# A change to a kernel

A Trainium2 kernel in Tile for eight cores. Each change is traced through the code before it is run; then its result is given, and at the end why.

## The inputs

From the reference program:

~~~python
kernel_name = 'mk_hybrid_d1_jaxref_r4_0f58e4'
~~~

The reference program's inputs, by name, type and shape, before any split over the cores:

~~~text
L0_attn_a_x: bfloat16 [32, 512, 256]
L0_attn_a_ln1_g: bfloat16 [256]
L0_attn_a_ln1_b: bfloat16 [256]
L0_attn_a_w_qkv: bfloat16 [256, 768]
L0_attn_a_b_qkv: bfloat16 [768]
L0_attn_a_w_out: bfloat16 [256, 256]
L0_attn_a_b_out: bfloat16 [256]
L0_attn_a_ln2_g: bfloat16 [256]
L0_attn_a_ln2_b: bfloat16 [256]
L0_attn_a_w1: bfloat16 [256, 1024]
L0_attn_a_b1: bfloat16 [1024]
L0_attn_a_w2: bfloat16 [1024, 256]
L0_attn_a_b2: bfloat16 [256]
L0_attn_b_Wq: bfloat16 [256, 256]
L0_attn_b_bq: bfloat16 [256]
L0_attn_b_Wk: bfloat16 [256, 256]
L0_attn_b_bk: bfloat16 [256]
L0_attn_b_Wv: bfloat16 [256, 256]
L0_attn_b_bv: bfloat16 [256]
L0_attn_b_Wo: bfloat16 [256, 256]
L0_attn_b_bo: bfloat16 [256]
L0_ffn_expert_embeddings: bfloat16 [8, 256]
L0_ffn_first_linear: bfloat16 [8, 512, 256]
L0_ffn_second_linear: bfloat16 [8, 256, 512]
~~~

## The kernel

This version passes the check below. Parts that the changes do not touch are left out, as marked.

~~~python
import numpy as np
import ml_dtypes
from concourse import mybir
import concourse.bass as bass
from concourse.ap import dram_disjoint_views
BF = mybir.dt.bfloat16
F32 = mybir.dt.float32
U32 = mybir.dt.uint32
I32 = mybir.dt.int32
ACT = mybir.ActivationFunctionType
ALU = mybir.AluOpType
AX = mybir.AxisListType
EPS = 1e-5
G8 = [list(range(8))]
CAP = 2048.0
def input_shard_spec():
    return {}
def _consts():
    bf = ml_dtypes.bfloat16
    i = np.arange(128)
    ident = np.eye(128, dtype=np.float32).astype(bf)
    tri = (i[:, None] <= i[None, :]).astype(np.float32).astype(bf)
# ... lines 23 to 48 left out
    def g(r, k):
        return 8 * k + (r if k % 2 == 0 else 7 - r)
    gm = np.zeros((8, 48), np.float32)
    for c in range(8):
        for r in range(8):
# ... lines 54 to 57 left out
            gm[c, 40 + r] = 1.0 if g(r, 3) < g(c, 3) else 0.0
    return dict(ident=ident, tri=tri, cmask=cmask, alibi=alibi, gm=gm,
                small=np.concatenate([hma, hmb, qcb], 1))
def bc(ap, n, axis):
    v = ap.unsqueeze(axis)
    shp = list(v.shape)
    shp[axis] = n
    return v.broadcast_to(shp)
def kernel(tc, ins, outs):
    nc = tc.nc
    out = outs[0]
    I = {k[3:]: v[tuple(slice(None) for _ in v.shape)] for k, v in ins.items()}
    C = _consts()
    D = {k: nc.inline_tensor(v, "cst_" + k) for k, v in C.items()}
    pid = nc.partition_id()
    from contextlib import ExitStack
    es = ExitStack()
    with es:
        wp = es.enter_context(tc.sbuf_pool(name="wp", bufs=1))
        t1 = es.enter_context(tc.sbuf_pool(name="t1", bufs=1))
        t2 = es.enter_context(tc.sbuf_pool(name="t2", bufs=2))
        t4 = es.enter_context(tc.sbuf_pool(name="t4", bufs=4))
        mo = es.enter_context(tc.sbuf_pool(name="mo", bufs=2))
        t3 = es.enter_context(tc.sbuf_pool(name="t3", bufs=3))
        mo4 = es.enter_context(tc.sbuf_pool(name="mo4", bufs=4))
        pmm = es.enter_context(tc.psum_pool(name="pmm", bufs=2))
        psc = es.enter_context(tc.psum_pool(name="psc", bufs=2))
        pac = es.enter_context(tc.psum_pool(name="pac", bufs=1))
        ppo = es.enter_context(tc.psum_pool(name="ppo", bufs=1))
        def mmt(shape, dt=F32):
            return pmm.tile(shape, dt, name="mm", tag="mm")
        def sct():
            return psc.tile([128, 2, 512], F32, name="sc", tag="sc")
        def act_(shape, dt=F32):
            return pac.tile(shape, dt, name="ac", tag="ac")
        def pot(shape, dt=F32):
            return ppo.tile(shape, dt, name="po", tag="po")
        xin = wp.tile([128, 16, 256], BF, name="xin")
        engs = [nc.sync, nc.scalar]
        def xload(k):
            off = (pid + 8 * k) if k % 2 == 0 else (8 * k + 7 - pid)
            nc.sync.dma_start(out=xin[:, 4 * k:4 * k + 4, :],
                              in_=I["attn_a_x"][bass.ds(off, 1), :, :].rearrange("a (t p) c -> p (a t) c", p=128))
        def load(name, shape, src, eng=nc.sync, dt=BF):
            t = wp.tile(shape, dt, name=name)
            eng.dma_start(out=t[:], in_=src)
            return t
        xload(0)
        ident = load("ident", [128, 128], D["ident"][:, :], eng=nc.scalar)
        colsb = wp.tile([128, 32], BF, name="colsb")
        nc.vector.memset(colsb[:], 0.0)
        ncol = [0]
        def colload(src, n, eng=nc.scalar):
            c0 = ncol[0]
            ncol[0] += n
            eng.dma_start(out=colsb[:, c0:c0 + n], in_=src.rearrange("(k p) -> p k", p=128))
            return c0
        cols = wp.tile([128, 32], F32, name="cols")
        with nc.allow_non_contiguous_dma(reason="tiny bias columns"):
            c_g1 = colload(I["attn_a_ln1_g"], 2)
            c_b1 = colload(I["attn_a_ln1_b"], 2)
            c_qk = colload(I["attn_a_b_qkv"][0:512], 4)
            wqkv = load("wqkv", [128, 2, 768], I["attn_a_w_qkv"].rearrange("(k p) n -> p k n", p=128), eng=nc.sync)
            nc.vector.tensor_copy(cols[:, 0:8], colsb[:, 0:8])
            small = load("small", [128, 13], D["small"][:, :], dt=F32, eng=nc.scalar)
            cmask = load("cmask", [128, 512], D["cmask"][:, :], eng=nc.scalar)
            xload(1)
            xload(2)
            xload(3)
            c_g2 = colload(I["attn_a_ln2_g"], 2, nc.sync)
            c_b2 = colload(I["attn_a_ln2_b"], 2, nc.sync)
            c_f1 = colload(I["attn_a_b1"], 8, nc.sync)
            c_bq = ncol[0]
            c_bk = c_bq + 4
            for a in range(4):
                for (c0, nm) in ((c_bq, "attn_b_bq"), (c_bk, "attn_b_bk")):
                    nc.sync.dma_start(out=colsb[32 * a:32 * a + 16, c0:c0 + 4],
                                      in_=I[nm].rearrange("(g a d) -> a d g", g=4, a=4)[a])
            c_bv = c_bk + 4
            nc.sync.dma_start(out=colsb[:, c_bv:c_bv + 2], in_=I["attn_b_bv"].rearrange("(k p) -> p k", p=128))
            nc.vector.tensor_copy(cols[:, 8:32], colsb[:, 8:32])
        hmq = wp.tile([128, 8, 64], BF, name="hmq")
        nc.vector.tensor_copy(hmq[:], bc(small[:, 0:8], 64, 2))
        hma, hmb, qcb = small[:, 0:8], small[:, 8:12], small[:, 12:13]
        bva = wp.tile([128, 256], BF, name="bva")
        nc.sync.dma_start(out=bva[:], in_=bc(I["attn_a_b_qkv"][512:768], 128, 0))
        brow = wp.tile([1, 3, 256], BF, name="brow")
# ... lines 145 to 147 left out
        ones = wp.tile([128, 128], BF, name="ones")
        nc.vector.memset(ones[:], 1.0)
        wo_a = wp.tile([128, 2, 256], BF, name="wo_a")
        for par in range(2):
# ... lines 152 to 154 left out
        w2 = load("w2", [128, 8, 256], I["attn_a_w2"].rearrange("(k p) n -> p k n", p=128))
        tri = load("tri", [128, 128], D["tri"][:, :])
        embn = load("embn", [8, 256], I["ffn_expert_embeddings"][:, :])
        gmt = wp.tile([128, 48], F32, name="gmt")
        nc.sync.dma_start(out=gmt[:], in_=D["gm"][bass.ds(pid, 1), :].broadcast_to([128, 48]))
        econ = wp.tile([128, 4], F32, name="econ")
        nc.vector.memset(econ[:], 2.718281828459045)
        iot = wp.tile([128, 8], F32, name="iot")
        nc.gpsimd.iota(iot[:], pattern=[[1, 8]], base=0, channel_multiplier=0, allow_small_or_imprecise_dtypes=True)
        X = wp.tile([128, 16, 256], F32, name="X")
        W1T = wp.tile([128, 8, 2, 512], BF, name="W1T")
        W2T = wp.tile([128, 8, 4, 256], BF, name="W2T")
        embT = wp.tile([128, 2, 8], BF, name="embT")
        wqk = wp.tile([128, 2, 2, 16, 32], BF, name="wqk")
        wv_b = wp.tile([128, 2, 256], BF, name="wv_b")
        wo_b = wp.tile([128, 2, 256], BF, name="wo_b")
        kadd = wp.tile([128, 4, 512], BF, name="kadd")
        qadd = wp.tile([128, 4], F32, name="qadd")
        SA, SB = 352, 160
        NA, NB = 8 * SA, 8 * SB
        xs = [[nc.dram_tensor("moe_xs%d%d" % (i, j), [n, 256], BF, kind="Internal") for j, n in enumerate((NA, NB))] for i in range(2)]
        ys = [[nc.dram_tensor("moe_ys%d%d" % (i, j), [n, 256], BF, kind="Internal") for j, n in enumerate((NA, NB))] for i in range(2)]
        hs = [[nc.dram_tensor("moe_hs%d%d" % (i, j), [512, 256], BF, kind="Internal") for j in range(4)] for i in range(2)]
        def late_consts():
            pe_ = mmt([128, 2, 8], BF)
            for kc in range(2):
                nc.tensor.transpose(pe_[:, kc, :], embn[:, kc * 128:(kc + 1) * 128], ident[0:8, 0:8])
            nc.vector.tensor_copy(embT[:], pe_[:])
            zt = wp.tile([128, 256], BF, name="zt")
            nc.gpsimd.memset(zt[:], 0.0)
            for i in range(2):
                for j, n in enumerate((NA, NB)):
                    nc.sync.dma_start(out=xs[i][j].rearrange("(p j) c -> p j c", p=128), in_=bc(zt[:], n // 128, 1))
            yield
        def b_consts():
            nc.sync.dma_start(out=wv_b[:], in_=I["attn_b_Wv"].rearrange("(k p) n -> p k n", p=128))
            nc.sync.dma_start(out=wo_b[:], in_=I["attn_b_Wo"].rearrange("(k p) n -> p k n", p=128))
            nc.sync.dma_start(out=kadd[:], in_=D["alibi"][:, :, :])
            nc.gpsimd.memset(wqk[:], 0.0)
            for i, nm in enumerate(("Wq", "Wk")):
                ws = t2.tile([128, 2, 256], BF, name="ws", tag="yt")
                nc.sync.dma_start(out=ws[:], in_=I["attn_b_" + nm].rearrange("(k p) n -> p k n", p=128))
                for kc in range(2):
                    nc.gpsimd.tensor_copy(wqk[:, i, kc, :, 0:16], ws[:, kc, :].rearrange("p (h d) -> p h d", d=16))
                yield
            for g in range(4):
                nc.gpsimd.tensor_scalar(kadd[:, g, :], kadd[:, g, :], cols[:, c_bk + g:c_bk + g + 1], None, op0=ALU.add)
                yield
            nc.vector.tensor_scalar(qadd[:], cols[:, c_bq:c_bq + 4], qcb, None, op0=ALU.add)
            pb = act_([1, 256])
            for kc in range(2):
                nc.tensor.matmul(pb[:], colsb[:, c_bv + kc:c_bv + kc + 1], wo_b[:, kc, :], start=kc == 0, stop=False)
            nc.tensor.matmul(pb[:], ones[0:1, 0:1], brow[:, 2, :], start=False, stop=True)
            bvr = wp.tile([1, 2, 256], BF, name="bvr")
            nc.vector.tensor_copy(bvr[:, 0, :], pb[:])
            nc.vector.tensor_tensor(bvr[:, 1, :], pb[:], bvr[:, 0, :], op=ALU.subtract)
            B3.append(bvr)
            yield
        B3 = []
        def prep_expert(e):
            s1 = t2.tile([128, 4, 256], BF, name="s1", tag="xg")
            nc.sync.dma_start(out=s1[:], in_=I["ffn_first_linear"][e].rearrange("(c p) h -> p c h", p=128))
            s2 = t2.tile([128, 2, 512], BF, name="s2", tag="yt")
            nc.sync.dma_start(out=s2[:], in_=I["ffn_second_linear"][e].rearrange("(c p) i -> p c i", p=128))
            p1 = mmt([128, 2, 512], BF)
            for hc in range(2):
                for ic in range(4):
                    nc.tensor.transpose(p1[:, hc, ic * 128:(ic + 1) * 128], s1[:, ic, hc * 128:(hc + 1) * 128], ident[:])
            nc.scalar.copy(W1T[:, e], p1[:])
            yield
            p2 = mmt([128, 4, 256], BF)
            for hc in range(2):
                for ic in range(4):
                    nc.tensor.transpose(p2[:, ic, hc * 128:(hc + 1) * 128], s2[:, hc, ic * 128:(ic + 1) * 128], ident[:])
            nc.vector.tensor_copy(W2T[:, e], p2[:])
            yield
        def weave(main, n_main, *chains):
            state = [[sum(n for _, n in c), 0, (x for gen, _ in c for x in gen)] for c in chains]
            for i, _ in enumerate(main):
                for st in state:
                    want = st[0] * (i + 1) // n_main
                    while st[1] < want:
                        if next(st[2], "end") == "end":
                            st[1] = st[0]
                            break
                        st[1] += 1
            alive = [st[2] for st in state]
            while alive:
                alive = [c for c in alive if next(c, "end") != "end"]
        def run(*gens):
            for gen in gens:
                for _ in gen:
                    pass
        def stats(src4, tag):
            st = t2.tile([128, 4, 6], F32, name="st" + tag)
            mv = mo4.tile([128, 4, 2], F32, name="mv" + tag)
            for t in range(4):
                nc.vector.bn_stats(st[:, t, :], src4[:, t, :])
                nc.vector.bn_aggr(mv[:, t, :], st[:, t, :])
            return mv
        def rsq(var, tag):
            a = t2.tile([128, 4], F32, name="rs_" + tag)
            r = mo4.tile([128, 4], F32, name="rr_" + tag)
            q = t2.tile([128, 4], F32, name="rq_" + tag)
            nc.vector.tensor_scalar(a[:], var, EPS, None, op0=ALU.add)
            nc.vector.tensor_scalar(r[:].bitcast(I32), a[:].bitcast(I32), -0.5, float(0x5F3759DF), op0=ALU.mult, op1=ALU.add)
            for _ in range(2):
                nc.vector.tensor_mul(q[:], r[:], r[:])
                nc.vector.scalar_tensor_tensor(q[:], q[:], -0.5, a[:], op0=ALU.mult, op1=ALU.mult)
                nc.vector.scalar_tensor_tensor(r[:], q[:], 1.5, r[:], op0=ALU.add, op1=ALU.mult)
            return r
        def norm(src4, m, r, tag):
            h = t2.tile([128, 4, 256], BF, name="h" + tag)
            for t in range(4):
                nc.vector.tensor_scalar(h[:, t, :], src4[:, t, :], m[:, t:t + 1], r[:, t:t + 1],
                                        op0=ALU.subtract, op1=ALU.mult)
            return h
        def transT(src):
            pt = mmt([128, 2, 512], BF)
            for kc in range(2):
                for t in range(4):
                    nc.tensor.transpose(pt[:, kc, t * 128:(t + 1) * 128], src[:, t, kc * 128:(kc + 1) * 128], ident[:])
            return pt
        def scaled_T(h, gcol, bcol, tag):
            hT = t2.tile([128, 2, 512], BF, name=tag)
            pt = transT(h)
            nc.vector.tensor_scalar(hT[:, 0, :], pt[:, 0, :], cols[:, gcol:gcol + 1], cols[:, bcol:bcol + 1],
                                    op0=ALU.mult, op1=ALU.add)
            nc.scalar.activation(hT[:, 1, :], pt[:, 1, :], ACT.Identity, bias=cols[:, bcol + 1:bcol + 2],
                                 scale=cols[:, gcol + 1:gcol + 2])
            return hT
# ... lines 286 to 289 left out
        def qb_half(s, hf):
            QB = t2.tile([128, 2, 4, 8, 64], BF, name="QB", tag="QB")
            for g in range(2):
                q4 = s.qt[:, g, hf * 256:hf * 256 + 256].rearrange("p (b q) -> p b q", q=64)
                nc.vector.tensor_tensor(QB[:, g], bc(q4, 8, 2), hmq[:].unsqueeze(1).broadcast_to([128, 4, 8, 64]), op=ALU.mult)
            s.QB.append(QB)
        def pre1(k):
            s = L1[k]
            x4 = xin[:, 4 * k:4 * k + 4, :]
            s.mv = mv = stats(x4, "a1")
            s.r1 = r1 = rsq(mv[:, :, 1], "a1")
            v2 = t2.tile([128, 4], F32, name="v2")
            nc.vector.tensor_mul(v2[:], r1[:], r1[:])
            nc.vector.tensor_mul(v2[:], v2[:], mv[:, :, 1])
            r2 = rsq(v2[:], "b")
            s.rr = mo4.tile([128, 4], F32, name="rr")
            nc.vector.tensor_mul(s.rr[:], r1[:], r2[:])
            s.nmr = mo4.tile([128, 4], F32, name="nmr")
            nc.vector.scalar_tensor_tensor(s.nmr[:], mv[:, :, 0], -1.0, r1[:], op0=ALU.mult, op1=ALU.mult)
            yield
        def front1(k):
            s = L1[k]
            x4 = xin[:, 4 * k:4 * k + 4, :]
            h = norm(x4, s.mv[:, :, 0], s.rr, "a")
            yield
            hT = scaled_T(h, c_g1, c_b1, "hT")
            s.KT = KT = t2.tile([128, 2, 576], BF, name="KT")
            nc.gpsimd.memset(KT[:, :, 0:64], 0.0)
            s.qt = t2.tile([128, 2, 512], BF, name="qt1")
            s.QB = []
            yield
            for g in range(2):
                pq = mmt([128, 512])
                for kc in range(2):
                    nc.tensor.matmul(pq[:], wqkv[:, kc, g * 128:(g + 1) * 128], hT[:, kc, :], start=kc == 0, stop=kc == 1)
                nc.scalar.activation(s.qt[:, g, :], pq[:], ACT.Identity, bias=cols[:, c_qk + g:c_qk + g + 1])
                yield
                pk = mmt([128, 512])
                for kc in range(2):
                    nc.tensor.matmul(pk[:], wqkv[:, kc, 256 + g * 128:256 + (g + 1) * 128], hT[:, kc, :], start=kc == 0, stop=kc == 1)
                nc.scalar.activation(KT[:, g, 64:576], pk[:], ACT.Identity, bias=cols[:, c_qk + 2 + g:c_qk + 3 + g])
                yield
            s.VA = VA = t2.tile([128, 4, 8, 33], BF, name="VA")
            s.VS = VS = t2.tile([128, 4, 8, 33], BF, name="VS")
            nc.gpsimd.memset(VA[:, :, :, 16], 1.0)
            nc.gpsimd.memset(VS[0:64, 0], 0.0)
            nc.gpsimd.memset(VS[0:64, 0, :, 16], 1.0)
            for t in range(4):
                pv = act_([128, 256])
                for kc in range(2):
                    nc.tensor.matmul(pv[:], hT[:, kc, t * 128:(t + 1) * 128], wqkv[:, kc, 512:768], start=kc == 0, stop=kc == 1)
                pv4 = pv[:].rearrange("p (h r d) -> p r h d", r=2, d=16)
                bv4 = bva[:].rearrange("p (h r d) -> p r h d", r=2, d=16)
                nc.vector.tensor_tensor(VA[:, t, :, 0:16], pv4[:, 0], bv4[:, 0], op=ALU.add)
                nc.vector.tensor_tensor(VA[:, t, :, 17:33], pv4[:, 1], bv4[:, 1], op=ALU.add)
                yield
            nc.sync.dma_start(out=VS[64:128, :], in_=VA[0:64, :])
            nc.sync.dma_start(out=VS[0:64, 1:4], in_=VA[64:128, 0:3])
            qb_half(s, 0)
            yield
        N_F1 = 11
        def main1(k):
            s = L1[k]
            s.R = R = t2.tile([128, 8, 8, 16], BF, name="Ra")
            for b in range(8):
                if b == 2:
                    qb_half(s, 1)
                QB = s.QB[b // 4]
                S = sct()
                for g in range(2):
                    nc.tensor.matmul(S[:, g, :], ident[:], cmask[:], start=True, stop=False)
                    nc.tensor.matmul(S[:, g, :], s.KT[:, g, b * 64:b * 64 + 128], QB[:, g, b % 4].rearrange("p h q -> p (h q)"),
                                     start=False, stop=True)
                Pt = t2.tile([128, 2, 512], BF, name="Pt", tag="P")
                nc.scalar.activation(Pt[:], S[:], ACT.Exp)
                po = pot([128, 8, 33])
                V = s.VS[:, b // 2] if b % 2 == 0 else s.VA[:, b // 2]
                for hp in range(8):
                    nc.tensor.matmul(po[:, hp, :], Pt[:, hp // 4, (hp % 4) * 128:(hp % 4) * 128 + 128], V[:, hp, :], start=True, stop=True)
                rc = t2.tile([128, 8], F32, name="rca")
                nc.vector.reciprocal(rc[:], po[:, :, 16])
                nc.vector.tensor_tensor(R[0:64, b], po[0:64, :, 0:16], bc(rc[0:64], 16, 2), op=ALU.mult)
                nc.vector.tensor_tensor(R[64:128, b], po[64:128, :, 17:33], bc(rc[64:128], 16, 2), op=ALU.mult)
                yield
        def back1(k):
            s = L1[k]
            x4 = xin[:, 4 * k:4 * k + 4, :]
            X4 = X[:, 4 * k:4 * k + 4, :]
            pt = mmt([128, 8, 128], BF)
            for b in range(8):
                nc.tensor.transpose(pt[:, b, :], s.R[:, b].rearrange("p h d -> p (h d)"), ident[:])
            OT = t2.tile([128, 2, 512], BF, name="OT")
            nc.vector.tensor_copy(OT[:, 0, :].rearrange("p (b q) -> p b q", q=64), pt[:, :, 0:64])
            nc.scalar.copy(OT[:, 1, :].rearrange("p (b q) -> p b q", q=64), pt[:, :, 64:128])
            yield
            x2 = t1.tile([128, 4, 256], F32, name="x2")
            for t in range(4):
                pj = act_([128, 256])
                for par in range(2):
                    nc.tensor.matmul(pj[:], OT[:, par, t * 128:(t + 1) * 128], wo_a[:, par, :], start=par == 0, stop=False)
                nc.tensor.matmul(pj[:], ones[0:1, :], brow[:, 0, :], start=False, stop=True)
                nc.vector.scalar_tensor_tensor(x2[:, t, :], x4[:, t, :], s.r1[:, t:t + 1], pj[:], op0=ALU.mult, op1=ALU.add)
                yield
            mv = stats(x2, "c")
            r = rsq(mv[:, :, 1], "c")
            h = norm(x2, mv[:, :, 0], r, "a")
            for t in range(4):
                nc.vector.scalar_tensor_tensor(X4[:, t, :], x2[:, t, :], s.nmr[:, t:t + 1], x4[:, t, :], op0=ALU.add, op1=ALU.add)
            yield
            h2T = scaled_T(h, c_g2, c_b2, "hT")
            yield
            G = [t3.tile([128, 4, 512], BF, name="G", tag="G") for _ in range(2)]
            for ic in range(8):
                pg = mmt([128, 512])
                for kc in range(2):
                    nc.tensor.matmul(pg[:], w1[:, kc, ic * 128:(ic + 1) * 128], h2T[:, kc, :], start=kc == 0, stop=kc == 1)
                nc.scalar.activation(G[ic // 4][:, ic % 4, :], pg[:], ACT.Gelu, bias=cols[:, c_f1 + ic:c_f1 + ic + 1])
            yield
            for t in range(4):
                pf = act_([128, 256])
                for ic in range(8):
                    nc.tensor.matmul(pf[:], G[ic // 4][:, ic % 4, t * 128:(t + 1) * 128], w2[:, ic, :], start=ic == 0, stop=False)
                nc.tensor.matmul(pf[:], ones[0:1, :], brow[:, 1, :], start=False, stop=True)
                nc.vector.tensor_tensor(X4[:, t, :], pf[:], X4[:, t, :], op=ALU.add)
                yield
        N_B1 = 12
        def front3(k):
            s = L3[k]
            X4 = X[:, 4 * k:4 * k + 4, :]
            mv = stats(X4, "a")
            r = rsq(mv[:, :, 1], "a")
            h = norm(X4, mv[:, :, 0], r, "a")
            yield
            hT = t2.tile([128, 2, 512], BF, name="hT")
            pt = transT(h)
            nc.scalar.copy(hT[:, 0, :], pt[:, 0, :])
            nc.vector.tensor_copy(hT[:, 1, :], pt[:, 1, :])
            yield
            s.QK = QK = t2.tile([128, 2, 4, 512], BF, name="QK", tag="QB")
            s.Vb = Vb = t2.tile([128, 4, 16, 17], BF, name="Vb", tag="VA")
            nc.gpsimd.memset(Vb[:, :, :, 16], 1.0)
            def qk(g):
                pq = mmt([128, 512])
                for kc in range(2):
                    nc.tensor.matmul(pq[:], wqk[:, 0, kc, 4 * g:4 * g + 4, :].rearrange("p h d -> p (h d)"), hT[:, kc, :], start=kc == 0, stop=kc == 1)
                nc.vector.tensor_scalar(QK[:, 0, g, :], pq[:], qadd[:, g:g + 1], None, op0=ALU.add)
                pk = mmt([128, 512])
                for kc in range(2):
                    nc.tensor.matmul(pk[:], wqk[:, 1, kc, 4 * g:4 * g + 4, :].rearrange("p h d -> p (h d)"), hT[:, kc, :], start=kc == 0, stop=kc == 1)
                nc.vector.tensor_tensor(QK[:, 1, g, :], pk[:], kadd[:, g, :], op=ALU.add)
            qk(0)
            yield
            for t in range(4):
                pv = act_([128, 256])
                for kc in range(2):
                    nc.tensor.matmul(pv[:], hT[:, kc, t * 128:(t + 1) * 128], wv_b[:, kc, :], start=kc == 0, stop=kc == 1)
                nc.vector.tensor_copy(Vb[:, t, :, 0:16], pv[:].rearrange("p (h d) -> p h d", d=16))
                yield
            for g in range(1, 4):
                qk(g)
                yield
        N_F3 = 10
        def mask3(s, g):
            QM = t3.tile([128, 4, 512], BF, name="QM", tag="G")
            for a in range(4):
                nc.vector.tensor_scalar(QM[:, a, :], s.QK[:, 0, g, :], hmb[:, a:a + 1], None, op0=ALU.mult)
            s.QM.append(QM)
        def main3(k):
            s = L3[k]
            s.Ob = Ob = t2.tile([128, 4, 256], BF, name="Ob", tag="VS")
            s.QM = []
            mask3(s, 0)
            for g in range(4):
                po = pot([128, 4, 4, 17])
                for a in range(4):
                    if a == 2 and g < 3:
                        mask3(s, g + 1)
                    QM = s.QM[g]
                    Pt = t2.tile([128, 4, 512], BF, name="Pb", tag="P")
                    for c in range(2):
                        S = sct()
                        for j in range(2):
                            kt = 2 * c + j
                            nc.tensor.matmul(S[:, j, :], s.QK[:, 1, g, kt * 128:(kt + 1) * 128], QM[:, a, :], start=True, stop=True)
                        nc.scalar.activation(Pt[:, 2 * c:2 * c + 2, :], S[:], ACT.Exp)
                    for q in range(4):
                        for kt in range(4):
                            nc.tensor.matmul(po[:, q, a, :], Pt[:, kt, q * 128:(q + 1) * 128], s.Vb[:, kt, 4 * g + a, :], start=kt == 0, stop=kt == 3)
                    yield
                rc = t2.tile([128, 4, 4], F32, name="rcb")
                nc.vector.reciprocal(rc[:], po[:, :, :, 16])
                for q in range(4):
                    nc.vector.tensor_tensor(Ob[:, q, 64 * g:64 * g + 64].rearrange("p (a d) -> p a d", d=16), po[:, q, :, 0:16],
                                            bc(rc[:, q, :], 16, 2), op=ALU.mult)
        def back3(k):
            s = L3[k]
            X4 = X[:, 4 * k:4 * k + 4, :]
            pt = transT(s.Ob)
            OT = t2.tile([128, 2, 512], BF, name="OT")
            nc.vector.tensor_copy(OT[:], pt[:])
            yield
            bvr = B3[0]
            for t in range(4):
                pj = act_([128, 256])
                for kc in range(2):
                    nc.tensor.matmul(pj[:], OT[:, kc, t * 128:(t + 1) * 128], wo_b[:, kc, :], start=kc == 0, stop=False)
                nc.tensor.matmul(pj[:], ones[0:1, :], bvr[:, 0, :], start=False, stop=False)
                nc.tensor.matmul(pj[:], ones[0:1, :], bvr[:, 1, :], start=False, stop=True)
                nc.vector.tensor_tensor(X4[:, t, :], pj[:], X4[:, t, :], op=ALU.add)
                yield
        N_B3 = 5
        class Moe:
            pass
        def moe_begin(mi):
            M = Moe()
            M.mi = mi
            M.cnt = mo.tile([128, 4, 8], F32, name="cnt")
            M.wk, M.cum, M.idx, M.oh, M.lpos, M.send = ([None] * 4 for _ in range(6))
            M.wsp = [None] * 4
            M.sc = [[], []]
            M.flb = mo.tile([128, 4], BF, name="flb")
            M.fli = mo.tile([128, 6], I32, name="fli")
            return M
        def route(M, k):
            X4 = X[:, 4 * k:4 * k + 4, :]
            cpy = nc.scalar.copy if M.mi == 0 else nc.vector.tensor_copy
            mv = stats(X4, "m")
            r = rsq(mv[:, :, 1], "m")
            yield
            h = t2.tile([128, 4, 256], BF, name="hm")
            xn = t1.tile([128, 4, 256], F32, name="xn")
            lo = t1.tile([128, 4, 256], BF, name="lo")
            for t in range(4):
                nc.vector.tensor_scalar(xn[:, t, :], X4[:, t, :], mv[:, t, 0:1], r[:, t:t + 1], op0=ALU.subtract, op1=ALU.mult)
            cpy(h[:], xn[:])
            nc.gpsimd.tensor_tensor(lo[:], xn[:], h[:], op=ALU.subtract)
            nc.sync.dma_start(out=hs[M.mi][k].rearrange("(t p) c -> p t c", p=128), in_=h[:])
            yield
            hT = t1.tile([128, 2, 512], BF, name="hTm")
            loT = t1.tile([128, 2, 512], BF, name="loT")
            for src, dst in ((h, hT), (lo, loT)):
                pt = transT(src)
                cpy(dst[:], pt[:])
                yield
            pl = act_([128, 4, 8])
            for t in range(4):
                for i, src in enumerate((hT, loT)):
                    for kc in range(2):
                        nc.tensor.matmul(pl[:, t, :], src[:, kc, t * 128:(t + 1) * 128], embT[:, kc, :],
                                         start=(i == 0 and kc == 0), stop=(i == 1 and kc == 1))
            lg = t2.tile([128, 4, 8], F32, name="lg")
            nc.vector.tensor_copy(lg[:], pl[:])
            yield
            m8 = t2.tile([128, 4, 8], F32, name="m8")
            ix = t2.tile([128, 4, 8], U32, name="ix")
# ... lines 545 to 547 left out
            ixf = t2.tile([128, 4, 2], F32, name="ixf")
            nc.vector.tensor_copy(ixf[:], ix[:, :, 0:2])
            dd = t2.tile([128, 4], F32, name="dd")
            nc.vector.tensor_sub(dd[:], m8[:, :, 1], m8[:, :, 0])
            ee = t2.tile([128, 4], F32, name="ee")
            nc.gpsimd.tensor_tensor(ee[:], econ[:], dd[:], op=ALU.pow)
            oh = mo4.tile([128, 2, 4, 8], F32, name="oh")
# ... lines 555 to 558 left out
            dn = t2.tile([128, 4], F32, name="dn")
            nc.vector.tensor_scalar(dn[:], ee[:], 1.0, None, op0=ALU.add)
            pr = t2.tile([128, 4, 2], F32, name="pr")
            nc.vector.reciprocal(pr[:, :, 0], dn[:])
            nc.vector.tensor_mul(pr[:, :, 1], pr[:, :, 0], ee[:])
            onp = t2.tile([128, 4, 2], F32, name="onp")
            nc.vector.tensor_scalar(onp[:], pr[:], 0.0, None, op0=ALU.is_gt)
            wk = mo4.tile([128, 4, 8], F32, name="wk")
            tmp = t2.tile([128, 4, 8], F32, name="tmpw")
# ... lines 568 to 570 left out
            on = t2.tile([128, 4, 8], BF, name="on")
# ... lines 572 to 580 left out
            cum = mo4.tile([128, 4, 8], F32, name="cum")
# ... lines 582 to 588 left out
        def slots(M, k, h, cum, oh, ixf, onp):
            S = SA if k < 2 else SB
            j = 0 if k < 2 else 1
            lc = mo4.tile([128, 4, 8], F32, name="lc")
# ... lines 593 to 597 left out
            pp = t2.tile([128, 2, 4, 8], F32, name="pp")
            nc.vector.tensor_tensor(pp[:], oh[:], bc(lc[:], 2, 1), op=ALU.mult)
            ps_ = t2.tile([128, 2, 4], F32, name="ps_")
            nc.vector.tensor_reduce(ps_[:], pp[:], axis=AX.X, op=ALU.add)
            inb = mo4.tile([128, 2, 4], F32, name="inb")
            nc.vector.tensor_scalar(inb[:], ps_[:], float(S), None, op0=ALU.is_le)
            nc.vector.tensor_tensor(inb[:], inb[:], onp[:].rearrange("p t s -> p s t"), op=ALU.mult)
            fi = t2.tile([128, 2, 4], F32, name="fi")
            nc.vector.scalar_tensor_tensor(fi[:], ixf[:].rearrange("p t s -> p s t"), float(S), ps_[:], op0=ALU.mult, op1=ALU.add)
            fs = t2.tile([128, 2, 4], F32, name="fs")
            nc.vector.tensor_scalar(fs[:], inb[:], -100000.0, 99999.0, op0=ALU.mult, op1=ALU.add)
            nc.vector.tensor_add(fs[:], fs[:], fi[:])
            si = t2.tile([128, 2, 4], U32, name="si")
# ... lines 611 to 613 left out
            gi = mo4.tile([128, 2, 4], U32, name="gi")
# ... lines 615 to 617 left out
            yield
        def scatter(M, k):
            S, j, si, h = M.send[k]
            for t in range(4):
                for s in range(2):
                    d = nc.gpsimd.indirect_dma_start(xs[M.mi][j][:, :], bass.IndirectOffsetOnAxis(ap=si[:, s, t:t + 1], axis=0),
                                                     h[:, t, :], None, bounds_check=8 * S - 1, oob_is_err=False)
                    for p in M.sc[j]:
                        tc.declare_no_dep(d.ins, p.ins, reason="each slot row is written by one token only")
                    M.sc[j].append(d)
                    yield
        N_S = 8
        N_R = 10
        def gather_counts(M, src, n, name):
            ev = mo.tile([128, 8, n], F32, name=name)
            with tc.collective(replica_groups=G8, shared_outs=[ev[:]], sems=1) as cc:
                (recv,) = cc.sems
                inc = cc.remote_dma_broadcast_einops(ev[:], src, remote_sem=recv, repeat="R p f -> S p R f")
                cc.wait_inc(recv, inc, acquire=[ev[:]])
            return ev
        def live(M, k, ofs):
# ... lines 639 to 642 left out
            if k < 3:
                pp = t2.tile([128, 2, 4, 8], F32, name="pp")
                nc.vector.tensor_tensor(pp[:], M.oh[k][:], bc(wk[:], 2, 1), op=ALU.mult)
                wsp = mo4.tile([128, 2, 4], F32, name="wsp")
# ... lines 647 to 650 left out
                fl = t2.tile([128, 1], F32, name="fl")
                nc.vector.tensor_reduce(fl[:], wk[:].rearrange("p t e -> p (t e)"), axis=AX.X, op=ALU.max)
                nc.vector.tensor_scalar(M.flb[:, k:k + 1], fl[:], 0.0, None, op0=ALU.is_gt)
        def flags(M, k0, k1):
            pf = act_([128, 4])
            nc.tensor.matmul(pf[:, k0:k1], ones[:], M.flb[:, k0:k1], start=True, stop=True)
            nc.vector.tensor_copy(M.fli[:, k0:k1], pf[:, k0:k1])
            with nc.allow_low_precision(reason="integer counts"):
                nc.vector.tensor_reduce(M.fli[:, 4 + k0 // 2:5 + k0 // 2], pf[:, k0:k1], axis=AX.X, op=ALU.add)
        def exchange01(M):
            M.ev = ev = gather_counts(M, M.cnt[:, 0:2, :].rearrange("p k e -> p (k e)"), 16, "ev01")
            yield
            evv = ev[:].rearrange("p r (k e) -> p e (r k)", e=8)
            for k in range(2):
                of8 = t2.tile([128, 8, 16], F32, name="of8")
                nc.vector.tensor_tensor(of8[:], evv, bc(gmt[:, 16 * k:16 * k + 16], 8, 1), op=ALU.mult)
                ofs = t2.tile([128, 8], F32, name="ofs")
                nc.vector.tensor_reduce(ofs[:], of8[:], axis=AX.X, op=ALU.add)
                live(M, k, ofs[:])
                yield
            M.tot = mo.tile([128, 8], F32, name="tot")
            nc.vector.tensor_reduce(M.tot[:], evv, axis=AX.X, op=ALU.add)
            flags(M, 0, 2)
            yield
        def exchange2(M):
            ev = gather_counts(M, M.cnt[:, 2, :], 8, "ev2")
            yield
            evv = ev[:].rearrange("p r e -> p e r")
            of8 = t2.tile([128, 8, 8], F32, name="of8")
            nc.vector.tensor_tensor(of8[:], evv, bc(gmt[:, 32:40], 8, 1), op=ALU.mult)
            ofs = t2.tile([128, 8], F32, name="ofs")
            nc.vector.tensor_reduce(ofs[:], of8[:], axis=AX.X, op=ALU.add)
            nc.vector.tensor_add(ofs[:], ofs[:], M.tot[:])
            live(M, 2, ofs[:])
            s2 = t2.tile([128, 8], F32, name="s2t")
            nc.vector.tensor_reduce(s2[:], evv, axis=AX.X, op=ALU.add)
            nc.vector.tensor_add(M.tot[:], M.tot[:], s2[:])
            al = t2.tile([128, 1], F32, name="al")
            nc.vector.tensor_reduce(al[:], M.tot[:], axis=AX.X, op=ALU.min)
            nc.vector.tensor_scalar(M.flb[:, 3:4], al[:], CAP, None, op0=ALU.is_lt)
            flags(M, 2, 4)
            yield
        N_X1, N_X2 = 4, 2
        def expert(M, j, e):
            mi = M.mi
            S = (SA, SB)[j]
            nt, rem = S // 128, S % 128
            r0 = e * S
            xg = t2.tile([128, 3, 256], BF, name="xg", tag="xg")
# ... lines 700 to 706 left out
            xT = t2.tile([128, 2, S], BF, name="xT", tag="xT")
            nc.vector.tensor_copy(xT[:], pt[:])
            yield
            HT = t2.tile([128, 4, S], BF, name="HTs", tag="HT")
# ... lines 711 to 721 left out
            yt = t2.tile([128, 3, 256], BF, name="yt", tag="yt")
# ... lines 723 to 734 left out
        N_E = 6
        def experts(M, j, es_, busy_act=False):
            for e in es_:
                M.busy_act = busy_act
                for _ in expert(M, j, e):
                    yield
                    M.busy_act = busy_act
        def dense(M, k):
            X4 = X[:, 4 * k:4 * k + 4, :]
            h = t2.tile([128, 4, 256], BF, name="hm")
            nc.sync.dma_start(out=h[:], in_=hs[M.mi][k].rearrange("(t p) c -> p t c", p=128))
            hT = t1.tile([128, 2, 512], BF, name="hTm")
            pt = transT(h)
            nc.vector.tensor_copy(hT[:], pt[:])
            with tc.For_i(0, 8) as e:
                HT = t3.tile([128, 4, 512], BF, name="HTr", tag="G")
# ... lines 751 to 755 left out
                for t in range(4):
# ... lines 757 to 759 left out
                    wcol = t2.tile([128, 1], F32, name="wcol")
                    nc.vector.tensor_copy(wcol[:], M.wk[k][:, t, bass.ds(e, 1)])
                    nc.vector.scalar_tensor_tensor(X4[:, t, :], py[:], wcol[:], X4[:, t, :], op0=ALU.mult, op1=ALU.add)
        def flag(M, c):
            return nc.values_load(M.fli[0:1, c:c + 1], min_val=0, max_val=256, skip_runtime_bounds_check_because="sum of at most two counts of at most 128")
        def rare01(M):
            with tc.If(flag(M, 4) > 0):
                for k in range(2):
                    with tc.If(flag(M, k) > 0):
                        dense(M, k)
        def rare23(M):
            with tc.If(flag(M, 5) > 0):
                with tc.If(flag(M, 2) > 0):
                    dense(M, 2)
                with tc.If(flag(M, 3) > 0):
                    run(route(M, 3))
                    ev = gather_counts(M, M.cnt[:, 3, :], 8, "ev2")
                    of8 = t2.tile([128, 8, 8], F32, name="of8")
                    nc.vector.tensor_tensor(of8[:], ev[:].rearrange("p r e -> p e r"), bc(gmt[:, 40:48], 8, 1), op=ALU.mult)
                    ofs = t2.tile([128, 8], F32, name="ofs")
                    nc.vector.tensor_reduce(ofs[:], of8[:], axis=AX.X, op=ALU.add)
                    nc.vector.tensor_add(ofs[:], ofs[:], M.tot[:])
                    live(M, 3, ofs[:])
                    dense(M, 3)
        def combine(M, k):
            gi = M.idx[k][0]
            j = 0 if k < 2 else 1
            for t in range(4):
                for s in range(2):
                    yg = mo4.tile([128, 256], BF, name="yg")
                    nc.gpsimd.indirect_dma_start(yg[:], None, ys[M.mi][j][:, :], bass.IndirectOffsetOnAxis(ap=gi[:, s, t:t + 1], axis=0))
                    nc.vector.scalar_tensor_tensor(X[:, 4 * k + t, :], yg[:], M.wsp[k][:, s, t:t + 1], X[:, 4 * k + t, :], op0=ALU.mult, op1=ALU.add)
                    yield
        N_C = 8
        def output(k):
            for hf in range(2):
                yo = t2.tile([128, 512], BF, name="yo")
                nc.vector.tensor_copy(yo[:], X[:, 4 * k + 2 * hf:4 * k + 2 * hf + 2, :].rearrange("p t c -> p (t c)"))
                ya = t2.tile([128, 8, 512], BF, name="ya", tag="QB")
# ... lines 799 to 804 left out
                    engs[r % 2].dma_start(out=out[g, 256 * hf:256 * hf + 256, :].rearrange("(t p) c -> p t c", p=128),
                                          in_=ya[:, r, :].rearrange("p (t c) -> p t c", c=256))
        M = moe_begin(0)
        M2 = moe_begin(1)
        run(pre1(0), front1(0))
        weave(main1(0), 8, [(pre1(1), 1), (front1(1), N_F1)], [(pre1(2), 1), (pre1(3), 1), (late_consts(), 1)] + [(prep_expert(e), 2) for e in range(4)])
        weave(main1(1), 8, [(back1(0), N_B1), (route(M, 0), N_R)], [(front1(2), N_F1), (prep_expert(4), 2), (prep_expert(5), 2)])
        weave(main1(2), 8, [(back1(1), N_B1), (route(M, 1), N_R)], [(scatter(M, 0), N_S)], [(front1(3), N_F1), (prep_expert(6), 2), (prep_expert(7), 2)])
        weave(main1(3), 8, [(scatter(M, 1), N_S), (experts(M, 0, range(8)), 8 * N_E)], [(exchange01(M), N_X1), (b_consts(), 8)])
        rare01(M)
        weave((x for gen in (back1(2), back1(3)) for x in gen), 2 * N_B1, [(combine(M, 0), N_C)])
        weave(route(M, 2), N_R, [(front3(0), N_F3)])
        weave(main3(0), 16, [(scatter(M, 2), N_S), (experts(M, 1, range(8)), 8 * N_E)], [(exchange2(M), N_X2), (combine(M, 1), N_C), (front3(1), N_F3)])
        rare23(M)
        weave(main3(1), 16, [(back3(0), N_B3), (route(M2, 0), N_R), (scatter(M2, 0), N_S)], [(combine(M, 2), N_C), (front3(2), N_F3)])
        weave(main3(2), 16, [(back3(1), N_B3), (route(M2, 1), N_R), (exchange01(M2), N_X1)], [(front3(3), N_F3)])
        weave(main3(3), 16, [(scatter(M2, 1), N_S), (experts(M2, 0, range(8), True), 8 * N_E)], [(back3(2), N_B3), (route(M2, 2), N_R), (scatter(M2, 2), N_S), (exchange2(M2), N_X2)])
        rare01(M2)
        weave(back3(3), N_B3, [(experts(M2, 1, range(0, 2)), 2 * N_E)], [(combine(M2, 0), N_C)])
        rare23(M2)
        output(3)
        output(0)
        weave(experts(M2, 1, range(2, 8)), 6 * N_E, [(combine(M2, 1), N_C)])
        output(1)
        run(combine(M2, 2))
        output(2)
~~~

## The check

Each version is built for the chip and then run in the instruction-level simulator with its race detector on. The run must end, and the outputs must be finite and agree with the reference within bounds. A version can fail by a data race, a semaphore race, a deadlock, NaN or inf, wrong values, a read of memory that it has not written, or a refusal by the build. The simulator fills memory that was never written with NaN and refuses most reads of bytes that still belong to an earlier tile. Tile gives a tile its slot at its first write; tiles of one tag take their slots in the order in which the code first writes them, while other ready work may be reordered; a deadlock over slots is found when the kernel is built. The race detector takes semaphore waits and drains, with what follows from them, as order. Queue order serves between TensorE's matmuls and transposes, except in the row-tile case below; on another engine it does not order a compute instruction's write after an earlier compute instruction's read, whatever the distance. It also counts as data races, when nothing orders them, two engines on one PSUM bank and 32-partition quadrant, reads included; two matmuls from different row tiles of one tiling mode into one bank and quadrant; and two Pool instructions in which different Q7 cores both read or both write the same 16 partitions, the cores being counted from each operand's start partition. A wait on an engine's compute instruction covers its earlier compute instructions. Most reads of SBUF or PSUM bytes last written under another tensor's name are refused, padding included.

## Change 1, to the kernel above

~~~diff
--- before.py
+++ after.py
@@ -82,7 +82,7 @@
         mo4 = es.enter_context(tc.sbuf_pool(name="mo4", bufs=4))
         pmm = es.enter_context(tc.psum_pool(name="pmm", bufs=2))
         psc = es.enter_context(tc.psum_pool(name="psc", bufs=2))
-        pac = es.enter_context(tc.psum_pool(name="pac", bufs=1))
+        pac = es.enter_context(tc.psum_pool(name="pac", bufs=2))
         ppo = es.enter_context(tc.psum_pool(name="ppo", bufs=1))
         def mmt(shape, dt=F32):
             return pmm.tile(shape, dt, name="mm", tag="mm")
@@ -808,13 +808,14 @@
         M2 = moe_begin(1)
         run(pre1(0), front1(0))
         weave(main1(0), 8, [(pre1(1), 1), (front1(1), N_F1)], [(pre1(2), 1), (pre1(3), 1), (late_consts(), 1)] + [(prep_expert(e), 2) for e in range(4)])
-        weave(main1(1), 8, [(back1(0), N_B1), (route(M, 0), N_R)], [(front1(2), N_F1), (prep_expert(4), 2), (prep_expert(5), 2)])
-        weave(main1(2), 8, [(back1(1), N_B1), (route(M, 1), N_R)], [(scatter(M, 0), N_S)], [(front1(3), N_F1), (prep_expert(6), 2), (prep_expert(7), 2)])
-        weave(main1(3), 8, [(scatter(M, 1), N_S), (experts(M, 0, range(8)), 8 * N_E)], [(exchange01(M), N_X1), (b_consts(), 8)])
+        weave(main1(1), 8, [(back1(0), N_B1)], [(front1(2), N_F1)], [(prep_expert(e), 2) for e in range(4, 8)])
+        weave(main1(2), 8, [(back1(1), N_B1)], [(front1(3), N_F1)], [(route(M, 0), N_R)])
+        weave(main1(3), 8, [(back1(2), N_B1)], [(route(M, 1), N_R)], [(scatter(M, 0), N_S)], [(b_consts(), 8)])
+        weave(back1(3), N_B1, [(scatter(M, 1), N_S)], [(exchange01(M), N_X1)], [(route(M, 2), N_R)])
+        weave(experts(M, 0, range(8)), 8 * N_E, [(scatter(M, 2), N_S), (exchange2(M), N_X2)])
         rare01(M)
-        weave((x for gen in (back1(2), back1(3)) for x in gen), 2 * N_B1, [(combine(M, 0), N_C)])
-        weave(route(M, 2), N_R, [(front3(0), N_F3)])
-        weave(main3(0), 16, [(scatter(M, 2), N_S), (experts(M, 1, range(8)), 8 * N_E)], [(exchange2(M), N_X2), (combine(M, 1), N_C), (front3(1), N_F3)])
+        weave(experts(M, 1, range(8)), 8 * N_E, [(combine(M, 0), N_C), (front3(0), N_F3)])
+        weave(main3(0), 16, [(combine(M, 1), N_C), (front3(1), N_F3)])
         rare23(M)
         weave(main3(1), 16, [(back3(0), N_B3), (route(M2, 0), N_R), (scatter(M2, 0), N_S)], [(combine(M, 2), N_C), (front3(2), N_F3)])
         weave(main3(2), 16, [(back3(1), N_B3), (route(M2, 1), N_R), (exchange01(M2), N_X1)], [(front3(3), N_F3)])
~~~

### Trace

1. The diff, hunk by hunk.
   - Hunk 1: `pac` goes from `bufs=1` to `bufs=2`. This touches the PSUM tag "ac", used on the printed lines by `act_` in `front1`, `back1`, `route`, `flags`, `b_consts`, `front3` and `back3`.
   - Hunk 2, `main1(1)`: `route(M, 0)` leaves. `back1(0)`, `front1(2)` and `prep_expert(4..7)` run as three chains (tags "mm", "ac", "xg", "yt", "hT").
   - `main1(2)`: `back1(1)`, `front1(3)` and `route(M, 0)`. `scatter(M, 0)` leaves.
   - `main1(3)`: `back1(2)`, `route(M, 1)`, `scatter(M, 0)` and `b_consts`. Experts and `exchange01` leave.
   - New: `back1(3)` as a main, with `scatter(M, 1)`, `exchange01(M)` and `route(M, 2)`.
   - New: `experts(M, 0, ...)` as a main, with `scatter(M, 2)` then `exchange2(M)`.
   - After `rare01(M)`: `experts(M, 1, ...)` as a main, with `combine(M, 0)` then `front3(0)`. `main3(0)` keeps only `combine(M, 1)` and `front3(1)`.

2. PSUM space. The Trainium skill's PSUM page gives 8 banks of 2 KiB per partition, 16 KiB in all. Tiles in PSUM are padded to a whole bank, and each tag takes `bufs` slots of its largest tile.
   - "mm": `[128, 512]` F32 is 512 × 4 = 2048 bytes. `[128, 2, 512]` BF is 1024 × 2 = 2048 bytes. `[128, 4, 256]` BF is 2048 bytes. One bank, `bufs=2`: at least 2 banks.
   - "sc": `psc.tile([128, 2, 512], F32, ...)` is 1024 × 4 = 4096 bytes, two banks, `bufs=2`: 4 banks.
   - "po": `[128, 8, 33]` F32 is 264 × 4 = 1056 bytes, and `[128, 4, 4, 17]` F32 is 272 × 4 = 1088 bytes. One bank, `bufs=1`: 1 bank.
   - "ac": `[128, 256]` F32 is 1024 bytes, padded to one bank. At `bufs=1` it takes 1 bank, and at `bufs=2` it takes 2.

3. The totals. Before: 2 + 4 + 1 + 1 = 8 banks, 16384 bytes, exactly the whole of PSUM. This agrees with the passing code, so no left-out tile there can be larger than its tag's slot. After: 2 + 4 + 2 + 1 = 9 banks, 18432 bytes against 16384, an excess of one bank.

4. Could two "ac" tiles share one bank, since two of 1024 bytes would fill 2048? The padding is per tile, to one bank, so the second slot begins a second bank. Packing would not rest on any printed line: `pac.tile(shape, dt, name="ac", tag="ac")` asks for ordinary slots.

5. Could one pool be closed before another needs its banks? All four are opened by `es.enter_context(tc.psum_pool(...))` in one `with es:` block, and `es` closes only at the end of the kernel. No pool is released between phases, so the four regions are alive together.

6. Could a pool come out smaller because its slots are never all used? `main1` calls `sct()` eight times with `Exp` reading the result, and `front1` calls `mmt` repeatedly. `front1` calls `act_([128, 256])` four times, and `main1` calls `pot` every trip. All four tags have tiles, and each tag takes `bufs` slots of its largest tile whether or not they are all used, so all four reservations stand. The ninth bank has no place. This step is followed to the failure: the build has no PSUM space.

7. The remaining places, starting with the routing order. Does `scatter(M, 0)` find `M.send[0]`? `route(M, 0)` is drained by the weave over `main1(2)`, since `while alive` exhausts every chain. `scatter(M, 0)` starts in the next weave, and its read `S, j, si, h = M.send[k]` therefore comes after. That `route` sets `M.send` lies in left-out lines, but its order before the scatter is kept. Likewise `route(M, 1)` precedes `scatter(M, 1)` and `exchange01(M)`, and `route(M, 2)` precedes `scatter(M, 2)` and `exchange2(M)`.

8. Tag "hm" in `t2` has two slots. `route(M, 0)` writes the first tile, `route(M, 1)` the second, `route(M, 2)` the third. The third needs the first released, whose last reader is `scatter(M, 0)`, drained in the weave over `main1(3)`. `route(M, 2)` comes in the following weave, beside `scatter(M, 1)`, which reads the second slot. No cycle over slots appears here.

9. Does `route(M, 2)` read finished data? It reads `X[:, 8:12, :]`, written by `back1(2)`, which is a chain of the weave over `main1(3)` and is exhausted there. `route(M, 0)` follows `back1(0)` and `route(M, 1)` follows `back1(1)` in the same way. This closes.

10. `exchange2(M)` now comes before `rare01(M)`. It adds `M.tot`, which `exchange01(M)` created in the earlier weave by `M.tot = mo.tile(...)`. `flags(M, 2, 4)` writes `M.fli` columns 2, 3 and 5, whereas `rare01` reads columns 4, 0 and 1. There is no overwrite.

11. Combines. `combine(M, 0)` gathers from `ys[0][0]`, which `experts(M, 0, ...)` should have filled in the previous weave; the lines of `expert` that store are left out. `experts(M, 1, ...)` beside it takes `j=1`, the other tensor pair. `front3(0)` follows `combine(M, 0)` in one chain, so `X` chunk 0 is complete when `stats(X4, "a")` reads it. `b_consts` is drained before, so `B3`, `wqk` and `kadd` exist.

12. Weight preparation: `prep_expert(4..7)` shares "xg" and "yt" with `expert` and with `ws` of `b_consts`. Those users are now in later weaves. `experts(M, 0, ...)` starts after all eight preparations. `L1[2]` and `L1[3]` are used by `back1` only after `main1(2)` and `main1(3)` have been issued. Nothing fails here on the printed lines.

13. Weighing. The reordering keeps each producer ahead of its consumer wherever the lines are printed. The bank count in steps 2 to 6 does not depend on any schedule: nine banks are asked of eight, by pools that live together. It is met at build time, before any race or value can be seen. The forecast is a refusal by the build for lack of PSUM space.

Verdict before the run: the build refuses it (chance of passing: 2 in 100).

### Result

The version was refused by the build.

~~~text
ValueError: Not enough space for pool "ppo" with 2 kb per partition, max_allocated=0 in MemoryType.PSUM. There was 0 banks left
Pool allocated at kernel.py:98
~~~

## Trying a fix

Steps 2 to 6 found it: "pmm" 2, "psc" 4 and "pac" 2 banks leave 0 for "ppo", whose slot is 2 kb. One bank must be returned; `bufs=2` on "pac" took it, whereas shrinking "pmm" or "psc" would disturb buffering that the change left alone.

~~~diff
--- before.py
+++ after.py
@@ -83,5 +83,5 @@
         pmm = es.enter_context(tc.psum_pool(name="pmm", bufs=2))
         psc = es.enter_context(tc.psum_pool(name="psc", bufs=2))
-        pac = es.enter_context(tc.psum_pool(name="pac", bufs=2))
+        pac = es.enter_context(tc.psum_pool(name="pac", bufs=1))
         ppo = es.enter_context(tc.psum_pool(name="ppo", bufs=1))
         def mmt(shape, dt=F32):
~~~

The total is again 2 + 4 + 1 + 1 = 8 banks, so "ppo" gets its place. The new weaves stay and now run with one "ac" slot. Every printed `act_` tile is evacuated before its generator yields, so interleaved chains should form no cycle. The order of "hm" tiles also allows each release. A left-out "ac" tile held over a yield, or a race in the moved exchanges, remains the risk. Chance of passing: 84 in 100.

The patched version passed the check.

The pass confirms that eight banks suffice and that the reordered weaves, with one "ac" slot, build and run clean under this check; the patched version was not run on a chip. The patch cures the fault. It gives up the second "ac" slot, and with it the chance that two such tiles are live together. Taking the bank from "pmm" instead, with `bufs=1`, also sums to 8, but no run tested it.

## Why change 1 failed

Each PSUM pool that is open takes the banks of its tags' slots, used or not at that moment, and the sum may not exceed 8. The count of 8 comes from the Trainium skill's PSUM page, and the refusal comes from the build. Before the change nothing was spare: one slot for the "ac" tag made the sum exactly 8.

On a chip. The build refuses this version, so no program exists and nothing reaches a chip.

The trace in hindsight. Steps 2, 3, 5 and 6 decided it and hold. Step 4 holds as well: had two "ac" slots shared a bank, the last pool would have had its place. Steps 7 to 12 could not be tested by the refused build. The patched version keeps the new weaves and passes, which bears out their conclusion that the reordering brings no fault under this check, with one "ac" slot. Step 7 leaned on left-out lines for `M.send`, and step 11 on those of `expert`; both say so.

To carry over. When a change raises `bufs` of a PSUM pool, or adds a pool, a tag or a larger tile in PSUM, multiply the banks of each tag's largest tile by its slots over all pools open together and compare the sum with 8, especially where the earlier version already used all 8.
